# Gated adjacency mixing followed by a group-routed mixture-of-experts layer

A Trainium2 kernel in raw Bass, and a series of changes to it. Each change is traced through the code, then its result is given.

The kernel adds a gated sigmoid-adjacency term to `x`, normalises the rows, scores the experts, picks six per token through group selection, and sorts the token-expert pairs into 128-row tiles of one expert each. Shared experts run first over `J` token tiles; the routed loop then runs `TILES` tiles through a ring of `RING` = 4 slots. In the routed loop `gpsimd` gathers rows into `xg` and scatter-accumulates `y` into two DRAM buffers, `tensor` transposes and multiplies, `scalar` applies Silu and scales by the routing weight, and `vector` gates and copies. Each hand-over is a counted semaphore such as `s_gath`, `s_xT`, `s_y`, `s_yc` and `s_add`. At the end `sync` loads both sums, `vector` adds them to `xs`, and each batch is stored.

## The inputs

The reference program's inputs, by name, type and shape:

~~~text
x: float32 [4, 256, 256]
ctx_512: float32 [4, 256, 64]
g_xattn: float32 [1]
g_ffn: float32 [1]
L0_xattn_W: float32 [1, 128]
L0_xattn_b: float32 [1]
L0_ffn_w_router: float32 [256, 32]
L0_ffn_corr_bias: float32 [32]
L0_ffn_gate_w: float32 [32, 256, 176]
L0_ffn_up_w: float32 [32, 256, 176]
L0_ffn_down_w: float32 [32, 176, 256]
L0_ffn_sh_gate_w: float32 [256, 352]
L0_ffn_sh_up_w: float32 [256, 352]
L0_ffn_sh_down_w: float32 [352, 256]
~~~

## The kernel

This version passes the check below.

~~~python
from contextlib import ExitStack
import concourse.bass as bass
from concourse import mybir
F32 = mybir.dt.float32
BF16 = mybir.dt.bfloat16
I32 = mybir.dt.int32
ALU = mybir.AluOpType
ACT = mybir.ActivationFunctionType
P = 128
P_ASEM = 0.6
EPS = 1e-5
TOPK = 6
GROUPS = 8
TOPK_GROUPS = 4
RING = 4
ABSENT = -3.0e38
CHOSEN = 3.0e38
BARRED = -1.0e30
def gated_xattn_moe(nc, x, ctx, g_xattn, g_ffn, w_adj, b_adj, w_router, corr_bias, gate_w, up_w, down_w,
                    sh_gate_w, sh_up_w, sh_down_w, out):
    B, N, H = x.shape
    D = ctx.shape[2]
    E, _, M = gate_w.shape
    T = B * N
    J = T // P
    HALVES = N // P
    K = H // P
    M2 = M - P
    SH = sh_gate_w.shape[1] // M
    PER = E // GROUPS
    PAIRS = T * TOPK
    TILES = (PAIRS - E) // P + E
    TILES += -TILES % RING
    ROW = H + E
    UNITS = J * SH
    with ExitStack() as stack:
        def sb(name, shape, dt=F32):
            return stack.enter_context(nc.sbuf_tensor(name, shape, dt))
        def bank(name):
            return stack.enter_context(nc.psum_tensor(name, [P, 512], F32))
        def sem(name):
            return stack.enter_context(nc.semaphore(name))
        rows_dram = nc.dram_tensor("rows_dram", [T + P, ROW], F32, kind="Internal").ap()
        slots_dram = nc.dram_tensor("slots_dram", [P * TILES, 1], I32, kind="Internal").ap()
        sums_dram = [nc.dram_tensor(f"sum{i}_dram", [T + P, H], F32, kind="Internal").ap() for i in range(2)]
        wgu = sb("wgu", [P, E, K, 2 * M])
        wd0 = sb("wd0", [P, E, H])
        wd1 = sb("wd1", [M2, E, H])
        sgu = sb("sgu", [P, SH, K, 2 * M])
        sd0 = sb("sd0", [P, SH, H])
        sd1 = sb("sd1", [M2, SH, H])
        xs = sb("xs", [P, J, H])
        xn = sb("xn", [P, J, H])
        xnT = sb("xnT", [P, K, T])
        ctxT = xnT[0:D, 0, :]
        ident = sb("ident", [P, P])
        before = sb("before", [P, P], BF16)
        ones = sb("ones", [P, P], BF16)
        zeros = sb("zeros", [P, ROW])
        pad_ids = sb("pad_ids", [P, TILES], I32)
        tok_ids = sb("tok_ids", [P, J], I32)
        part_i = sb("part_i", [P, 1], I32)
        part_f = sb("part_f", [P, 1])
        wij = sb("wij", [D, 2])
        wj_wide = sb("wj_wide", [D, P])
        badj = sb("badj", [P, 1])
        gates = sb("gates", [P, 2])
        tg = sb("tg", [P, 2])
        kx = sb("kx", [P, 2])
        cb = sb("cb", [P, E])
        wr = sb("wr", [P, K, E])
        stats = sb("stats", [P, J, 6])
        mv = sb("mv", [P, J, 2])
        rstd = sb("rstd", [P, J])
        power = sb("power", [P, J])
        xa = sb("xa", [P, J])
        xc = sb("xc", [P, J])
        sib = sb("sib", [P, J])
        scores = sb("scores", [P, J, E])
        gkey = sb("gkey", [P, J, GROUPS + 8 - TOPK_GROUPS])
        gmark = sb("gmark", [P, J, GROUPS + 8 - TOPK_GROUPS])
        best = sb("best", [P, J, 8])
        key = sb("key", [P, J, E + 8 - TOPK])
        mark = sb("mark", [P, J, E + 8 - TOPK])
        chosen = sb("chosen", [P, J, E])
        chosen_b = sb("chosen_b", [P, J, E], BF16)
        comb = sb("comb", [P, J, E])
        cnt_i = sb("cnt_i", [P, 2, E], I32)
        ntile = sb("ntile", [P, E])
        tend = sb("tend", [P, E])
        tbase = sb("tbase", [P, E])
        zero_e = sb("zero_e", [P, E])
        slot_i = sb("slot_i", [P, J, 8], I32)
        past = sb("past", [P, E])
        tile_e = sb("tile_e", [P, 1])
        experts = sb("experts", [1, P], I32)
        slot_ids = sb("slot_ids", [P, TILES], I32)
        idx = sb("idx", [P, 2 * RING], I32)
        wt = sb("wt", [P, RING])
        sg = sb("sg", [P, 2, M])
        h = sb("h", [P, 2, M])
        hT = sb("hT", [P, 2, 2, P])
        y = sb("y", [P, RING, H])
        xn_flat = xn[:, :, :].rearrange("p j c -> p (j c)")
        xg = xn_flat[:, 0:RING * ROW].rearrange("p (s c) -> p s c", s=RING)
        xT = xn_flat[:, RING * ROW:RING * ROW + 2 * H].rearrange("p (s k t) -> p s k t", s=2, k=K)
        ctx_sb = y[:, 0:2, :].rearrange("p a (b d) -> p (a b) d", d=D)
        sig, mix = y[:, 0:2, :], y[:, 2:4, :]
        sfc = y[:, 0, :].rearrange("p (j e) -> p j e", e=E)
        pos_i, pos_t, pos_q = (y[:, i, :].bitcast(I32).rearrange("p (j e) -> p j e", e=E) for i in (1, 2, 3))
        pair = chosen[:, :, :].rearrange("p j e -> p (j e)").rearrange("p (a b) -> p a b", a=4)
        pX = [bank(f"pX{i}") for i in range(2)]
        pG = [bank(f"pG{i}") for i in range(2)]
        pH = [bank(f"pH{i}") for i in range(2)]
        pY = [bank(f"pY{i}") for i in range(2)]
        xn_banks = [pX[0], pX[1], pY[0], pY[1]]
        pos_bank, count_bank, expert_bank = pH[0], pG[0], pG[1]
        s_x, s_ctx, s_small, s_wr = sem("s_x"), sem("s_ctx"), sem("s_small"), sem("s_wr")
        s_shw, s_expw = sem("s_shw"), sem("s_expw")
        s_const, s_clear = sem("s_const"), sem("s_clear")
        s_dve = sem("s_dve")
        s_pool = sem("s_pool")
        s_tanh, s_ctxT, s_ctxTc, s_wide, s_sj, s_sib = (sem(n) for n in
            ("s_tanh", "s_ctxT", "s_ctxTc", "s_wide", "s_sj", "s_sib"))
        s_var, s_rstd, s_sig, s_x1 = sem("s_var"), sem("s_rstd"), sem("s_sig"), sem("s_x1")
        s_xn, s_xnT, s_xnTc, s_logit, s_score = (sem(n) for n in ("s_xn", "s_xnT", "s_xnTc", "s_logit", "s_score"))
        s_chosen, s_comb, s_pos, s_slot, s_tile_e, s_eT, s_experts = (sem(n) for n in
            ("s_chosen", "s_comb", "s_pos", "s_slot", "s_tile_e", "s_eT", "s_experts"))
        s_rows, s_pads, s_scat, s_ids = sem("s_rows"), sem("s_pads"), sem("s_scat"), sem("s_ids")
        s_gu, s_silu, s_h, s_hT, s_hTc, s_y, s_yc = (sem(n) for n in
            ("s_gu", "s_silu", "s_h", "s_hT", "s_hTc", "s_y", "s_yc"))
        s_xT, s_xTc, s_wt, s_idx = sem("s_xT"), sem("s_xTc"), sem("s_wt"), sem("s_idx")
        s_go = sem("s_go")
        s_gath = [sem(f"s_gath{i}") for i in range(RING)]
        s_add = [sem(f"s_add{i}") for i in range(RING)]
        s_sums, s_fin, s_out = sem("s_sums"), sem("s_fin"), sem("s_out")
        x_rows = x.rearrange("b (h p) c -> p (b h) c", p=P)
        out_rows = out.rearrange("b (h p) c -> p (b h) c", p=P)
        block = stack.enter_context(nc.Block())
        @block.sync
        def _(sp):
            sp.dma_start(ctx_sb, ctx.rearrange("b (h p) d -> p (b h) d", p=P)).then_inc(s_ctx, 16)
            for b in range(B):
                sp.dma_start(xs[:, b * HALVES:(b + 1) * HALVES, :],
                             x_rows[:, b * HALVES:(b + 1) * HALVES, :]).then_inc(s_x, 16)
            sp.dma_start(wr[:, :, :], w_router.rearrange("(k p) e -> p k e", p=P)).then_inc(s_wr, 16)
            for s in range(SH):
                cols = slice(s * M, (s + 1) * M)
                sp.dma_start(sgu[:, s, :, 0:M], sh_gate_w[:, cols].rearrange("(k p) m -> p k m", p=P)).then_inc(s_shw, 16)
                sp.dma_start(sgu[:, s, :, M:2 * M], sh_up_w[:, cols].rearrange("(k p) m -> p k m", p=P)).then_inc(s_shw, 16)
                sp.dma_start(sd0[:, s, :], sh_down_w[s * M:s * M + P, :]).then_inc(s_shw, 16)
                sp.dma_start(sd1[:, s, :], sh_down_w[s * M + P:(s + 1) * M, :]).then_inc(s_shw, 16)
            for e in range(E):
                sp.dma_start(wgu[:, e, :, 0:M], gate_w[e].rearrange("(k p) m -> p k m", p=P)).then_inc(s_expw, 16)
                sp.dma_start(wgu[:, e, :, M:2 * M], up_w[e].rearrange("(k p) m -> p k m", p=P)).then_inc(s_expw, 16)
            for e in range(0, E, 8):
                sp.dma_start(wd0[:, e:e + 8, :], down_w[e:e + 8, 0:P, :].rearrange("e p c -> p e c")).then_inc(s_expw, 16)
                sp.dma_start(wd1[:, e:e + 8, :], down_w[e:e + 8, P:M, :].rearrange("e p c -> p e c")).then_inc(s_expw, 16)
            for s in range(RING):
                sp.wait_ge(s_add[s], 16 * (TILES // RING))
            for i, into in enumerate((xn[:, :, :], xnT[:, :, :].rearrange("p k t -> p (k t)").rearrange("p (j c) -> p j c", c=H))):
                sp.dma_start(into, sums_dram[i][0:T, :].rearrange("(j p) c -> p j c", p=P)).then_inc(s_sums, 16)
            for b in range(B):
                sp.wait_ge(s_fin, b + 1)
                sp.dma_start(out_rows[:, b * HALVES:(b + 1) * HALVES, :],
                             xs[:, b * HALVES:(b + 1) * HALVES, :]).then_inc(s_out, 16)
            sp.wait_ge(s_out, 16 * B)
        @block.gpsimd
        def _(pool):
            made = [0]
            def chain(ins):
                made[0] += 1
                ins.then_inc(s_pool, 1)
                pool.wait_ge(s_pool, made[0])
            chain(pool.memset(ident[:, :], 0.0))
            pool.affine_select(out=ident[:, :], in_=ident[:, :], compare_op=ALU.not_equal, fill=1.0,
                               base=0, pattern=[[-1, P]], channel_multiplier=1).then_inc(s_const, 1)
            pool.memset(power[:, :], -0.5)
            pool.memset(ones[:, :], 1.0).then_inc(s_const, 1)
            chain(pool.memset(before[:, :], 0.0))
            chain(pool.affine_select(out=before[:, :], in_=before[:, :], compare_op=ALU.is_ge, fill=1.0,
                                     base=0, pattern=[[-1, P]], channel_multiplier=1))
            pool.iota(part_i[:, :], pattern=[[0, 1]], base=0, channel_multiplier=1).then_inc(s_const, 1)
            pool.iota(tok_ids[:, :], pattern=[[P, J]], base=0, channel_multiplier=1)
            chain(pool.iota(pad_ids[:, :], pattern=[[0, TILES]], base=T, channel_multiplier=1))
            pool.dma_start(slots_dram.rearrange("(p t) o -> p (t o)", p=P), pad_ids[:, :]).then_inc(s_pads, 16)
            chain(pool.memset(zeros[:, :], 0.0))
            pool.dma_start(rows_dram[T:T + P, :], zeros[:, :]).then_inc(s_clear, 16)
            for s in range(2):
                for j in range(J + 1):
                    pool.dma_start(sums_dram[s][j * P:(j + 1) * P, :], zeros[:, 0:H]).then_inc(s_clear, 16)
            for n in range(2):
                pool.wait_ge(s_var, n + 1)
                pool.tensor_tensor(out=rstd[:, :], in0=rstd[:, :], in1=power[:, :], op=ALU.pow).then_inc(s_rstd, 1)
            pool.wait_ge(s_pads, 16)
            pool.wait_ge(s_slot, 1)
            for j in range(J):
                for k in range(TOPK):
                    pool.indirect_dma_start(slots_dram[:, :], bass.IndirectOffsetOnAxis(ap=slot_i[:, j, k:k + 1], axis=0),
                                            tok_ids[:, j:j + 1], None).then_inc(s_scat, 16)
            pool.wait_ge(s_scat, 16 * J * TOPK)
            pool.dma_start(slot_ids[:, :], slots_dram.rearrange("(p t) o -> p (t o)", p=P)).then_inc(s_ids, 16)
            pool.wait_ge(s_rows, 16 * (B + 1))
            pool.wait_ge(s_clear, 16 * (1 + 2 * (J + 1)))
            pool.wait_ge(s_ids, 16)
            for s in range(RING):
                chain(pool.tensor_copy(idx[:, s:s + 1], slot_ids[:, s:s + 1]))
                pool.indirect_dma_start(xg[:, s, :], None, rows_dram[:, :],
                                        bass.IndirectOffsetOnAxis(ap=idx[:, s:s + 1], axis=0)).then_inc(s_gath[s], 16)
            def turn(i, s, more, first=False):
                t = i * RING + s
                if not first:
                    pool.wait_ge(s_add[s], 16 * i)
                pool.tensor_copy(idx[:, RING + s:RING + s + 1], slot_ids[:, bass.ds(t, 1)]).then_inc(s_idx, 1)
                if more:
                    pool.wait_ge(s_xT, t + 1)
                    pool.wait_ge(s_wt, t + 1)
                    pool.tensor_copy(idx[:, s:s + 1], slot_ids[:, bass.ds(t + RING, 1)]).then_inc(s_idx, 1)
                    pool.wait_ge(s_idx, 2 * t + 2)
                    pool.sem_inc(s_go, 1)
                    pool.indirect_dma_start(xg[:, s, :], None, rows_dram[:, :],
                                            bass.IndirectOffsetOnAxis(ap=idx[:, s:s + 1], axis=0)).then_inc(s_gath[s], 16)
                else:
                    pool.wait_ge(s_idx, 2 * (TILES - RING) + s + 1)
                pool.wait_ge(s_yc, t + (J + 1))
                if s >= 2:
                    pool.wait_ge(s_add[s - 2], i * 16 + 16)
                elif not first:
                    pool.wait_ge(s_add[s + 2], i * 16)
                pool.sem_inc(s_go, 1)
                pool.indirect_dma_start(sums_dram[s % 2][:, :],
                                        bass.IndirectOffsetOnAxis(ap=idx[:, RING + s:RING + s + 1], axis=0),
                                        y[:, s, :], None, compute_op=ALU.add).then_inc(s_add[s], 16)
            for s in range(RING):
                turn(0, s, True, first=True)
            with pool.Fori(1, TILES // RING - 1) as i:
                for s in range(RING):
                    turn(i, s, True)
            for s in range(RING):
                turn(TILES // RING - 1, s, False)
        @block.scalar
        def _(act):
            for c in range(2):
                act.dma_start(wij[:, c:c + 1], w_adj[:, c * D:(c + 1) * D].rearrange("o d -> d o")).then_inc(s_small, 16)
            act.dma_start(gates[:, 0:1], g_xattn.partition_broadcast(P)).then_inc(s_small, 16)
            act.dma_start(gates[:, 1:2], g_ffn.partition_broadcast(P)).then_inc(s_small, 16)
            act.dma_start(badj[:, :], b_adj.partition_broadcast(P)).then_inc(s_small, 16)
            act.dma_start(cb[:, :], corr_bias.partition_broadcast(P)).then_inc(s_small, 16)
            act.wait_ge(s_small, 96)
            nc.scalar.activation(tg[:, :], gates[:, :], ACT.Tanh).then_inc(s_tanh, 1)
            for c in range(2):
                act.wait_ge(s_ctxT, c + 1)
                nc.scalar.activation(ctxT[:, c * 512:(c + 1) * 512], pX[c][0:D, :], ACT.Copy).then_inc(s_ctxTc, 1)
            act.wait_ge(s_sib, 1)
            for j in range(J):
                b = j // HALVES
                if j == 0:
                    act.wait_ge(s_sj, B + 1)
                if j >= 2:
                    act.wait_ge(s_x1, j - 1)
                nc.scalar.activation(sig[:, j % 2, :], pG[b // 2][:, (b % 2) * N:(b % 2 + 1) * N], ACT.Sigmoid,
                                     bias=sib[:, j:j + 1]).then_inc(s_sig, 1)
            for j in range(0, J):
                if j % HALVES == HALVES - 1:
                    b = j // HALVES
                    act.wait_ge(s_xn, j + 1)
                    act.dma_start(rows_dram[0:T, 0:H].rearrange("(j p) c -> p j c", p=P)[:, b * HALVES:(b + 1) * HALVES, :],
                                  xn[:, b * HALVES:(b + 1) * HALVES, :]).then_inc(s_rows, 16)
                act.wait_ge(s_xnT, j + 1)
                nc.scalar.activation(xnT[:, :, j * P:(j + 1) * P],
                                     xn_banks[j % 4][:, 0:K * P].rearrange("p (k t) -> p k t", k=K),
                                     ACT.Copy).then_inc(s_xnTc, 1)
            act.wait_ge(s_logit, 1)
            nc.scalar.activation(scores[:, :, :].rearrange("p j e -> p (j e)"), pH[1][:, 0:J * E],
                                 ACT.Sigmoid).then_inc(s_score, 1)
            act.wait_ge(s_comb, 1)
            act.dma_start(rows_dram[0:T, H:ROW].rearrange("(j p) c -> p j c", p=P), comb[:, :, :]).then_inc(s_rows, 16)
            def silu(n, par):
                act.wait_ge(s_gu, n + 1)
                nc.scalar.activation(sg[:, par, :], pG[par][:, 0:M], ACT.Silu).then_inc(s_silu, 1)
            for n in range(UNITS):
                silu(n, n % 2)
            def copy_xT(t, par):
                act.wait_ge(s_xT, t + 1)
                nc.scalar.activation(xT[:, par, :, :].rearrange("p k t -> p (k t)"), pX[par][:, 0:K * P],
                                     ACT.Copy).then_inc(s_xTc, 1)
            def scale_y(t, s, reused, i):
                act.wait_ge(s_y, t + (J + 1))
                act.wait_ge(s_wt, t + 1)
                if reused:
                    act.wait_ge(s_add[s], i * 16)
                nc.scalar.activation(y[:, s, :], pY[s % 2][:, 0:H], ACT.Copy, scale=wt[:, s:s + 1]).then_inc(s_yc, 1)
            copy_xT(0, 0)
            silu(UNITS, 0)
            copy_xT(1, 1)
            def turn(i, s, left, reused=True):
                t = i * RING + s
                if left > 1:
                    silu(t + (UNITS + 1), (s + 1) % 2)
                if left > 2:
                    copy_xT(t + 2, s % 2)
                scale_y(t, s, reused, i)
            for s in range(RING):
                turn(0, s, TILES, reused=False)
            with act.Fori(1, TILES // RING - 1) as i:
                for s in range(RING):
                    turn(i, s, TILES)
            for s in range(RING):
                turn(TILES // RING - 1, s, RING - s)
        @block.tensor
        def _(pe):
            pe.wait_ge(s_const, 1)
            pe.wait_ge(s_ctx, 16)
            for j in range(J):
                ins = nc.tensor.transpose(pX[j // 4][0:D, (j % 4) * P:(j % 4 + 1) * P], ctx_sb[:, j, :], ident[:, :])
                if j % 4 == 3:
                    ins.then_inc(s_ctxT, 1)
            pe.wait_ge(s_small, 96)
            pe.wait_ge(s_wide, 1)
            pe.wait_ge(s_ctxTc, 2)
            for j in range(J):
                ins = nc.tensor.matmul(pH[0][:, j:j + 1], ctxT[:, j * P:(j + 1) * P], wij[:, 0:1], start=True, stop=True)
            ins.then_inc(s_sj, 1)
            for b in range(B):
                nc.tensor.matmul(pG[b // 2][:, (b % 2) * N:(b % 2 + 1) * N], wj_wide[:, :],
                                 ctxT[:, b * N:(b + 1) * N], start=True, stop=True).then_inc(s_sj, 1)
            for j in range(J):
                pe.wait_ge(s_xn, j + 1)
                if j >= 4:
                    pe.wait_ge(s_xnTc, j - 3)
                for k in range(K):
                    ins = nc.tensor.transpose(xn_banks[j % 4][:, k * P:(k + 1) * P], xn[:, j, k * P:(k + 1) * P], ident[:, :])
                ins.then_inc(s_xnT, 1)
            pe.wait_ge(s_wr, 16)
            for j in range(J):
                pe.wait_ge(s_xnTc, j + 1)
                for k in range(K):
                    ins = nc.tensor.matmul(pH[1][:, j * E:(j + 1) * E], xnT[:, k, j * P:(j + 1) * P], wr[:, k, :],
                                           start=(k == 0), stop=(k == K - 1))
            ins.then_inc(s_logit, 1)
            pe.wait_ge(s_chosen, 1)
            pe.wait_ge(s_const, 3)
            flat = chosen_b[:, :, :].rearrange("p j e -> p (j e)")
            nc.tensor.matmul(pos_bank[:, 0:J * E], before[:, :], flat, start=True, stop=False)
            for d in range(1, J):
                nc.tensor.matmul(pos_bank[:, d * E:J * E], ones[:, :], flat[:, 0:(J - d) * E], start=False, stop=(d == J - 1))
            for j in range(J):
                ins = nc.tensor.matmul(count_bank[:, 0:E], ones[:, :], chosen_b[:, j, :], start=(j == 0), stop=(j == J - 1))
            ins.then_inc(s_pos, 1)
            pe.wait_ge(s_tile_e, 1)
            nc.tensor.transpose(expert_bank[0:1, 0:P], tile_e[:, :], ident[:, :]).then_inc(s_eT, 1)
            pe.wait_ge(s_experts, 1)
            def gate_up(n, par, left, w):
                for k in range(K):
                    ins = nc.tensor.matmul(pG[par][:, 0:2 * M], left(k), w(k), start=(k == 0), stop=(k == K - 1))
                ins.then_inc(s_gu, 1)
            def turn_h(n, par):
                pe.wait_ge(s_h, n + 1)
                nc.tensor.transpose(pH[par][:, 0:P], h[:, par, 0:P], ident[:, :])
                nc.tensor.transpose(pH[par][0:M2, P:2 * P], h[:, par, P:M], ident[:, :]).then_inc(s_hT, 1)
            def down(n, par, bank, w0, w1, start, stop):
                pe.wait_ge(s_hTc, n + 1)
                nc.tensor.matmul(bank[:, 0:H], hT[:, par, 0, :], w0, start=start, stop=False)
                ins = nc.tensor.matmul(bank[:, 0:H], hT[0:M2, par, 1, :], w1, start=False, stop=stop)
                if stop:
                    ins.then_inc(s_y, 1)
            pe.wait_ge(s_shw, 16 * 4 * SH)
            def shared_gate_up(n):
                gate_up(n, n % 2, lambda k: xnT[:, k, (n // SH) * P:(n // SH + 1) * P], lambda k: sgu[:, n % SH, k, :])
            shared_gate_up(0)
            for n in range(UNITS):
                if n + 1 < UNITS:
                    shared_gate_up(n + 1)
                turn_h(n, n % 2)
                j, part = n // SH, n % SH
                if part == 0 and j >= 2:
                    pe.wait_ge(s_yc, j - 1)
                down(n, n % 2, pY[j % 2], sd0[:, part, :], sd1[:, part, :], part == 0, part == SH - 1)
            def transpose_x(s, rounds, par):
                pe.wait_ge(s_gath[s], 16 * rounds)
                for k in range(K):
                    ins = nc.tensor.transpose(pX[par][:, k * P:(k + 1) * P], xg[:, s, k * P:(k + 1) * P], ident[:, :])
                ins.then_inc(s_xT, 1)
            def routed_gate_up(t, par, e):
                pe.wait_ge(s_xTc, t + 1)
                gate_up(None, par, lambda k: xT[:, par, k, :], lambda k: wgu[:, bass.ds(e, 1), k, :])
            pe.wait_ge(s_expw, 16 * (2 * E + 2 * (E // 8)))
            def look_up(t):
                return pe.value_load(experts[0:1, bass.ds(t, 1)], min_val=0, max_val=E - 1)
            transpose_x(0, 1, 0)
            e_now = look_up(0)
            routed_gate_up(0, 0, e_now)
            transpose_x(1, 1, 1)
            def turn(i, s, left):
                t = i * RING + s
                e = look_up(t)
                turn_h(t + UNITS, s % 2)
                if left > 1:
                    routed_gate_up(t + 1, (s + 1) % 2, look_up(t + 1))
                if left > 2:
                    transpose_x((s + 2) % RING, i + (1 if s + 2 < RING else 2), s % 2)
                pe.wait_ge(s_yc, t + (J - 1))
                down(t + UNITS, s % 2, pY[s % 2], wd0[:, bass.ds(e, 1), :], wd1[:, bass.ds(e, 1), :], True, True)
            with pe.Fori(0, TILES // RING - 1) as i:
                for s in range(RING):
                    turn(i, s, TILES)
            for s in range(RING):
                turn(TILES // RING - 1, s, RING - s)
        @block.vector
        def _(dve):
            made = [0]
            V = nc.vector
            def link(ins):
                made[0] += 1
                ins.then_inc(s_dve, 1)
                dve.wait_ge(s_dve, made[0])
            dve.wait_ge(s_small, 96)
            V.tensor_copy(wj_wide[:, :], wij[:, 1:2].to_broadcast([D, P])).then_inc(s_wide, 1)
            V.memset(gkey[:, :, :], ABSENT)
            V.memset(key[:, :, :], ABSENT)
            V.memset(zero_e[:, :], 0.0)
            dve.wait_ge(s_tanh, 1)
            V.tensor_scalar(kx[:, 0:1], tg[:, 0:1], 1.0 - P_ASEM, None, ALU.mult)
            link(V.tensor_scalar(kx[:, 1:2], tg[:, 0:1], P_ASEM, None, ALU.mult))
            def norm_stats(n):
                for j in range(J):
                    if n == 0 and j % HALVES == 0:
                        dve.wait_ge(s_x, 16 * B)
                    link(V.bn_stats(stats[:, j, :], xs[:, j, :]))
                for j in range(J):
                    ins = V.bn_aggr(mv[:, j, :], stats[:, j, :])
                link(ins)
                V.tensor_scalar(rstd[:, :], mv[:, :, 1], EPS, None, ALU.add).then_inc(s_var, 1)
                dve.wait_ge(s_rstd, n + 1)
            norm_stats(0)
            link(V.tensor_scalar(xa[:, :], rstd[:, :], kx[:, 0:1], None, ALU.mult))
            link(V.scalar_tensor_tensor(xc[:, :], mv[:, :, 0], -1.0, xa[:, :], op0=ALU.mult, op1=ALU.mult))
            link(V.tensor_scalar(xa[:, :], xa[:, :], 1.0, None, ALU.add))
            dve.wait_ge(s_sj, 1)
            V.tensor_scalar(sib[:, :], pH[0][:, 0:J], badj[:, 0:1], None, ALU.add).then_inc(s_sib, 1)
            for j in range(J):
                link(V.tensor_scalar(mix[:, j % 2, :], xs[:, j, :], xa[:, j:j + 1], xc[:, j:j + 1], ALU.mult, ALU.add))
                dve.wait_ge(s_sig, j + 1)
                V.scalar_tensor_tensor(xs[:, j, :], sig[:, j % 2, :], kx[:, 1:2], mix[:, j % 2, :],
                                       op0=ALU.mult, op1=ALU.add).then_inc(s_x1, 1)
            dve.wait_ge(s_x1, J)
            norm_stats(1)
            for j in range(J):
                V.tensor_scalar(xn[:, j, :], xs[:, j, :], mv[:, j, 0:1], rstd[:, j:j + 1],
                                ALU.subtract, ALU.mult).then_inc(s_xn, 1)
            dve.wait_ge(s_score, 1)
            link(V.tensor_tensor(sfc[:, :, :], scores[:, :, :],
                                 cb[:, :].unsqueeze(1).to_broadcast([P, J, E]), ALU.add))
            four = sfc[:, :, :].rearrange("p j (g e) -> p (j g) e", e=PER)
            V.tensor_tensor(pair[:, 0, :], four[:, :, 0], four[:, :, 1], ALU.max)
            V.tensor_tensor(pair[:, 1, :], four[:, :, 0], four[:, :, 1], ALU.min)
            V.tensor_tensor(pair[:, 2, :], four[:, :, 2], four[:, :, 3], ALU.max)
            link(V.tensor_tensor(pair[:, 3, :], four[:, :, 2], four[:, :, 3], ALU.min))
            link(V.tensor_tensor(pair[:, 1, :], pair[:, 1, :], pair[:, 3, :], ALU.max))
            link(V.tensor_tensor(pair[:, 3, :], pair[:, 0, :], pair[:, 2, :], ALU.min))
            V.tensor_tensor(pair[:, 0, :], pair[:, 0, :], pair[:, 2, :], ALU.max)
            link(V.tensor_tensor(pair[:, 1, :], pair[:, 1, :], pair[:, 3, :], ALU.max))
            link(V.tensor_tensor(gkey[:, :, 0:GROUPS], pair[:, 0, :].rearrange("p (j g) -> p j g", g=GROUPS),
                                 pair[:, 1, :].rearrange("p (j g) -> p j g", g=GROUPS), ALU.add))
            def choose(marks, keys, n, top):
                for j in range(J):
                    ins = V.max(best[:, j, :], keys[:, j, 0:n])
                link(ins)
                link(V.memset(best[:, :, top:8], ABSENT))
                for j in range(J):
                    ins = V.match_replace(out=marks[:, j, :], in_to_replace=best[:, j, :], in_values=keys[:, j, :],
                                          imm_value=CHOSEN)
                link(ins)
            choose(gmark, gkey, GROUPS, TOPK_GROUPS)
            link(V.tensor_scalar(gmark[:, :, 0:GROUPS], gmark[:, :, 0:GROUPS], CHOSEN, BARRED, ALU.is_lt, ALU.mult))
            for e in range(PER):
                ins = V.tensor_tensor(key[:, :, 0:E].rearrange("p j (g e) -> p j g e", e=PER)[:, :, :, e],
                                      sfc[:, :, :].rearrange("p j (g e) -> p j g e", e=PER)[:, :, :, e],
                                      gmark[:, :, 0:GROUPS], ALU.add)
            link(ins)
            choose(mark, key, E, TOPK)
            V.tensor_scalar(chosen_b[:, :, :], mark[:, :, 0:E], CHOSEN, None, ALU.is_equal).then_inc(s_chosen, 1)
            link(V.tensor_scalar(chosen[:, :, :], mark[:, :, 0:E], CHOSEN, None, ALU.is_equal))
            V.scalar_tensor_tensor(comb[:, :, :], scores[:, :, :], tg[:, 1:2], chosen[:, :, :],
                                   op0=ALU.mult, op1=ALU.mult).then_inc(s_comb, 1)
            dve.wait_ge(s_pos, 1)
            link(V.tensor_scalar(cnt_i[:, 0, :], count_bank[:, 0:E], float(P - 1), None, ALU.add))
            link(V.tensor_scalar(cnt_i[:, 1, :], cnt_i[:, 0, :], 7, None, ALU.logical_shift_right))
            link(V.tensor_scalar(ntile[:, :], cnt_i[:, 1, :], 1.0, None, ALU.max))
            link(V.tensor_tensor_scan(tend[:, :], ntile[:, :], zero_e[:, :], 0.0, ALU.add, ALU.add))
            link(V.tensor_tensor(tbase[:, :], tend[:, :], ntile[:, :], ALU.subtract))
            link(V.tensor_copy(pos_i[:, :, :].rearrange("p j e -> p (j e)"), pos_bank[:, 0:J * E]))
            V.tensor_scalar(pos_t[:, :, :], pos_i[:, :, :], 7, None, ALU.logical_shift_right)
            link(V.tensor_scalar(pos_q[:, :, :], pos_i[:, :, :], P - 1, None, ALU.bitwise_and))
            link(V.scalar_tensor_tensor(mark[:, :, 0:E], pos_q[:, :, :], float(TILES), pos_t[:, :, :],
                                        op0=ALU.mult, op1=ALU.add))
            link(V.tensor_tensor(mark[:, :, 0:E], mark[:, :, 0:E], tbase[:, :].unsqueeze(1).to_broadcast([P, J, E]), ALU.add))
            link(V.scalar_tensor_tensor(mark[:, :, 0:E], mark[:, :, 0:E], 1.0, chosen[:, :, :], op0=ALU.add, op1=ALU.mult))
            for j in range(J):
                ins = V.max(best[:, j, :], mark[:, j, 0:E])
            link(ins)
            V.tensor_scalar(slot_i[:, :, :], best[:, :, :], -1.0, None, ALU.add).then_inc(s_slot, 1)
            dve.wait_ge(s_const, 3)
            link(V.tensor_copy(part_f[:, :], part_i[:, :]))
            link(V.tensor_scalar(past[:, :], tend[:, :], part_f[:, 0:1], None, ALU.is_le))
            link(V.reduce_sum(tile_e[:, :], past[:, :], axis=mybir.AxisListType.X))
            V.tensor_scalar(tile_e[:, :], tile_e[:, :], float(E - 1), None, ALU.min).then_inc(s_tile_e, 1)
            dve.wait_ge(s_eT, 1)
            V.tensor_copy(experts[0:1, :], expert_bank[0:1, 0:P]).then_inc(s_experts, 1)
            dve.wait_ge(s_experts, 1)
            def gate(n, par):
                dve.wait_ge(s_silu, n + 1)
                V.tensor_tensor(h[:, par, :], sg[:, par, :], pG[par][:, M:2 * M], ALU.mult).then_inc(s_h, 1)
            def copy_hT(n, par):
                dve.wait_ge(s_hT, n + 1)
                V.tensor_copy(hT[:, par, 0, :], pH[par][:, 0:P])
                V.tensor_copy(hT[0:M2, par, 1, :], pH[par][0:M2, P:2 * P]).then_inc(s_hTc, 1)
            gate(0, 0)
            for n in range(UNITS):
                if n + 1 < UNITS:
                    gate(n + 1, (n + 1) % 2)
                if n >= 2:
                    dve.wait_ge(s_y, n // SH - 1 if n % SH == 0 else (n - 1) // SH)
                copy_hT(n, n % 2)
                if n % SH == SH - 1:
                    j = n // SH
                    dve.wait_ge(s_y, j + 1)
                    V.scalar_tensor_tensor(xs[:, j, :], pY[j % 2][:, 0:H], tg[:, 1:2], xs[:, j, :],
                                           op0=ALU.mult, op1=ALU.add).then_inc(s_yc, 1)
            def copy_weight(t, s, rounds):
                e = dve.value_load(experts[0:1, bass.ds(t, 1)], min_val=0, max_val=E - 1)
                dve.wait_ge(s_gath[s], 16 * rounds)
                V.tensor_copy(wt[:, s:s + 1], xg[:, s, bass.ds(e + H, 1)]).then_inc(s_wt, 1)
            copy_weight(0, 0, 1)
            gate(UNITS, 0)
            copy_weight(1, 1, 1)
            def turn(i, s, left, first=False):
                t = i * RING + s
                if not first or s >= 2:
                    dve.wait_ge(s_y, t + (J - 1))
                copy_hT(t + UNITS, s % 2)
                if left > 1:
                    gate(t + (UNITS + 1), (s + 1) % 2)
                if left > 2:
                    if not first or s >= 2:
                        dve.wait_ge(s_yc, t + (J - 1))
                    copy_weight(t + 2, (s + 2) % RING, i + (1 if s + 2 < RING else 2))
            for s in range(RING):
                turn(0, s, TILES, first=True)
            with dve.Fori(1, TILES // RING - 1) as i:
                for s in range(RING):
                    turn(i, s, TILES)
            for s in range(RING):
                turn(TILES // RING - 1, s, RING - s)
            dve.wait_ge(s_sums, 32)
            dve.wait_ge(s_yc, J + TILES)
            second = xnT[:, :, :].rearrange("p k t -> p (k t)").rearrange("p (j c) -> p j c", c=H)
            for b in range(B):
                js = slice(b * HALVES, (b + 1) * HALVES)
                link(V.tensor_tensor(xn[:, js, :], xn[:, js, :], second[:, js, :], ALU.add))
                V.tensor_tensor(xs[:, js, :], xs[:, js, :], xn[:, js, :], ALU.add).then_inc(s_fin, 1)
_INS = ['x', 'ctx_512', 'g_xattn', 'g_ffn', 'L0_xattn_W', 'L0_xattn_b', 'L0_ffn_w_router', 'L0_ffn_corr_bias',
        'L0_ffn_gate_w', 'L0_ffn_up_w', 'L0_ffn_down_w', 'L0_ffn_sh_gate_w', 'L0_ffn_sh_up_w', 'L0_ffn_sh_down_w']
_OUTS = [((4, 256, 256), 'float32')]
def kernel(**inputs):
    import numpy as _np
    import concourse.bacc as _bacc
    from concourse import mybir as _mybir
    from concourse.bass_utils import run_bass_kernel_spmd as _run
    nc = _bacc.Bacc("TRN2", target_bir_lowering=False, num_devices=1)
    arrays, args = {}, []
    for name in _INS:
        a = _np.ascontiguousarray(inputs[name])
        arrays[f"in_{name}_dram"] = a
        args.append(nc.dram_tensor(f"in_{name}_dram", a.shape, _mybir.dt.from_np(a.dtype), kind="ExternalInput").ap())
    for i, (shape, dtype) in enumerate(_OUTS):
        dt = _mybir.dt.from_np(_np.dtype(dtype))
        args.append(nc.dram_tensor(f"out_{i}_dram", shape, dt, kind="ExternalOutput").ap())
    gated_xattn_moe(nc, *args)
    r = _run(nc, [arrays], core_ids=[0])
    got = tuple(r.results[0][f"out_{i}_dram"] for i in range(len(_OUTS)))
    return got[0]
~~~

## The check

Each version is built for the chip and then run in the instruction-level simulator with its race detector on. The run must end, and the outputs must be finite and agree with the reference within bounds. A version can fail by a data race (a PSUM bank conflict among them), a semaphore race, a deadlock, NaN or inf, wrong values, a read of memory that it has not written, or a refusal by the build. The simulator fills memory that was never written with NaN and refuses most reads of bytes that still belong to an earlier tile.

## Change 1, to the kernel above

~~~diff
--- before.py
+++ after.py
@@ -42,7 +42,7 @@
             return stack.enter_context(nc.semaphore(name))
         rows_dram = nc.dram_tensor("rows_dram", [T + P, ROW], F32, kind="Internal").ap()
         slots_dram = nc.dram_tensor("slots_dram", [P * TILES, 1], I32, kind="Internal").ap()
-        sums_dram = [nc.dram_tensor(f"sum{i}_dram", [T + P, H], F32, kind="Internal").ap() for i in range(2)]
+        sums_dram = [nc.dram_tensor(f"sum{i}_dram", [T + P, H], F32, kind="Internal").ap() for i in range(RING)]
         wgu = sb("wgu", [P, E, K, 2 * M])
         wd0 = sb("wd0", [P, E, H])
         wd1 = sb("wd1", [M2, E, H])
@@ -104,6 +104,9 @@
         xn_flat = xn[:, :, :].rearrange("p j c -> p (j c)")
         xg = xn_flat[:, 0:RING * ROW].rearrange("p (s c) -> p s c", s=RING)
         xT = xn_flat[:, RING * ROW:RING * ROW + 2 * H].rearrange("p (s k t) -> p s k t", s=2, k=K)
+        wide = [xnT[:, :, :].rearrange("p k t -> p (k t)")] + [
+            wgu[:, a:a + 3, :, :].rearrange("p e k m -> p (e k m)")[:, 0:J * H] for a in (0, 3)]
+        sums = [xn[:, :, :]] + [w.rearrange("p (j c) -> p j c", c=H) for w in wide]
         ctx_sb = y[:, 0:2, :].rearrange("p a (b d) -> p (a b) d", d=D)
         sig, mix = y[:, 0:2, :], y[:, 2:4, :]
         sfc = y[:, 0, :].rearrange("p (j e) -> p j e", e=E)
@@ -133,7 +136,8 @@
         s_go = sem("s_go")
         s_gath = [sem(f"s_gath{i}") for i in range(RING)]
         s_add = [sem(f"s_add{i}") for i in range(RING)]
-        s_sums, s_fin, s_out = sem("s_sums"), sem("s_fin"), sem("s_out")
+        s_sums = [sem(f"s_sums{b}") for b in range(B)]
+        s_fin, s_out = sem("s_fin"), sem("s_out")
         x_rows = x.rearrange("b (h p) c -> p (b h) c", p=P)
         out_rows = out.rearrange("b (h p) c -> p (b h) c", p=P)
         block = stack.enter_context(nc.Block())
@@ -158,8 +162,10 @@
                 sp.dma_start(wd1[:, e:e + 8, :], down_w[e:e + 8, P:M, :].rearrange("e p c -> p e c")).then_inc(s_expw, 16)
             for s in range(RING):
                 sp.wait_ge(s_add[s], 16 * (TILES // RING))
-            for i, into in enumerate((xn[:, :, :], xnT[:, :, :].rearrange("p k t -> p (k t)").rearrange("p (j c) -> p j c", c=H))):
-                sp.dma_start(into, sums_dram[i][0:T, :].rearrange("(j p) c -> p j c", p=P)).then_inc(s_sums, 16)
+            for b in range(B):
+                js = slice(b * HALVES, (b + 1) * HALVES)
+                for i, into in enumerate(sums):
+                    sp.dma_start(into[:, js, :], sums_dram[i][0:T, :].rearrange("(j p) c -> p j c", p=P)[:, js, :]).then_inc(s_sums[b], 16)
             for b in range(B):
                 sp.wait_ge(s_fin, b + 1)
                 sp.dma_start(out_rows[:, b * HALVES:(b + 1) * HALVES, :],
@@ -201,7 +207,7 @@
             pool.wait_ge(s_scat, 16 * J * TOPK)
             pool.dma_start(slot_ids[:, :], slots_dram.rearrange("(p t) o -> p (t o)", p=P)).then_inc(s_ids, 16)
             pool.wait_ge(s_rows, 16 * (B + 1))
-            pool.wait_ge(s_clear, 16 * (1 + 2 * (J + 1)))
+            pool.wait_ge(s_clear, 16 * (1 + RING))
             pool.wait_ge(s_ids, 16)
             for s in range(RING):
                 chain(pool.tensor_copy(idx[:, s:s + 1], slot_ids[:, s:s + 1]))
@@ -223,12 +229,8 @@
                 else:
                     pool.wait_ge(s_idx, 2 * (TILES - RING) + s + 1)
                 pool.wait_ge(s_yc, t + (J + 1))
-                if s >= 2:
-                    pool.wait_ge(s_add[s - 2], i * 16 + 16)
-                elif not first:
-                    pool.wait_ge(s_add[s + 2], i * 16)
                 pool.sem_inc(s_go, 1)
-                pool.indirect_dma_start(sums_dram[s % 2][:, :],
+                pool.indirect_dma_start(sums_dram[s][:, :],
                                         bass.IndirectOffsetOnAxis(ap=idx[:, RING + s:RING + s + 1], axis=0),
                                         y[:, s, :], None, compute_op=ALU.add).then_inc(s_add[s], 16)
             for s in range(RING):
@@ -552,13 +554,13 @@
                     turn(i, s, TILES)
             for s in range(RING):
                 turn(TILES // RING - 1, s, RING - s)
-            dve.wait_ge(s_sums, 32)
-            dve.wait_ge(s_yc, J + TILES)
-            second = xnT[:, :, :].rearrange("p k t -> p (k t)").rearrange("p (j c) -> p j c", c=H)
             for b in range(B):
                 js = slice(b * HALVES, (b + 1) * HALVES)
-                link(V.tensor_tensor(xn[:, js, :], xn[:, js, :], second[:, js, :], ALU.add))
-                V.tensor_tensor(xs[:, js, :], xs[:, js, :], xn[:, js, :], ALU.add).then_inc(s_fin, 1)
+                dve.wait_ge(s_sums[b], 16 * RING)
+                V.tensor_tensor(sums[0][:, js, :], sums[0][:, js, :], sums[1][:, js, :], ALU.add)
+                link(V.tensor_tensor(sums[2][:, js, :], sums[2][:, js, :], sums[3][:, js, :], ALU.add))
+                link(V.tensor_tensor(xs[:, js, :], xs[:, js, :], sums[0][:, js, :], ALU.add))
+                V.tensor_tensor(xs[:, js, :], xs[:, js, :], sums[2][:, js, :], ALU.add).then_inc(s_fin, 1)
 _INS = ['x', 'ctx_512', 'g_xattn', 'g_ffn', 'L0_xattn_W', 'L0_xattn_b', 'L0_ffn_w_router', 'L0_ffn_corr_bias',
         'L0_ffn_gate_w', 'L0_ffn_up_w', 'L0_ffn_down_w', 'L0_ffn_sh_gate_w', 'L0_ffn_sh_up_w', 'L0_ffn_sh_down_w']
 _OUTS = [((4, 256, 256), 'float32')]
~~~

The change gives each ring slot its own `sums_dram` buffer, drops the waits between alternate scatters, lowers the `s_clear` threshold, and adds the four sums per batch, two of them loaded into `wgu`. Two things are to be checked: whether all rows of all four `sums_dram` buffers are zeroed before `gpsimd` accumulates into them, and whether `wgu` has had its last matmul read before `sums` loads overwrite it.

After the diff `sums_dram` has `RING` = 4 buffers. The scatter in `turn` writes `sums_dram[s][:, :]` for `s` from 0 to 3 with `compute_op=ALU.add`, so it reads each destination row first. The zero fills still stand under `for s in range(2):` and `for j in range(J + 1):`, nine for `sums_dram[0]` and nine for `sums_dram[1]`. `pool.wait_ge(s_clear, 16 * (1 + RING))` asks for 80 of the 304 counts that nineteen clears post. None of those counts stands for buffer 2 or 3, whose first write is an accumulate.

For `wgu`, the last tile's `routed_gate_up` precedes its `down` on PE, and the Trainium skill's "TensorE: Matmul & The Clock Gate" has matmuls complete in program order. `s_y`, `s_yc` and `s_add[3]` follow, and `sp` waits for every `s_add` before it loads. That place holds.

Memory never written is NaN, and NaN plus `y` is NaN. The rows that `sp` loads from `sums_dram[2]` are therefore all NaN.

Verdict: it produces NaN or inf.

Result: the version produced NaN or inf.

~~~text
NonfiniteError: sum2_dram has 65536 nan elements, 100%
~~~

## Change 2, to the kernel above

~~~diff
--- before.py
+++ after.py
@@ -217,17 +217,17 @@
                     pool.wait_ge(s_wt, t + 1)
                     pool.tensor_copy(idx[:, s:s + 1], slot_ids[:, bass.ds(t + RING, 1)]).then_inc(s_idx, 1)
                     pool.wait_ge(s_idx, 2 * t + 2)
-                    pool.sem_inc(s_go, 1)
+                    pool.wait_ge(s_ids, 16)
                     pool.indirect_dma_start(xg[:, s, :], None, rows_dram[:, :],
                                             bass.IndirectOffsetOnAxis(ap=idx[:, s:s + 1], axis=0)).then_inc(s_gath[s], 16)
                 else:
                     pool.wait_ge(s_idx, 2 * (TILES - RING) + s + 1)
-                pool.wait_ge(s_yc, t + (J + 1))
+                pool.wait_ge(s_yc, t + (UNITS + 1))
                 if s >= 2:
                     pool.wait_ge(s_add[s - 2], i * 16 + 16)
                 elif not first:
                     pool.wait_ge(s_add[s + 2], i * 16)
-                pool.sem_inc(s_go, 1)
+                pool.wait_ge(s_ids, 16)
                 pool.indirect_dma_start(sums_dram[s % 2][:, :],
                                         bass.IndirectOffsetOnAxis(ap=idx[:, RING + s:RING + s + 1], axis=0),
                                         y[:, s, :], None, compute_op=ALU.add).then_inc(s_add[s], 16)
@@ -254,8 +254,8 @@
             act.wait_ge(s_sib, 1)
             for j in range(J):
                 b = j // HALVES
-                if j == 0:
-                    act.wait_ge(s_sj, B + 1)
+                if j % HALVES == 0:
+                    act.wait_ge(s_sj, b + 2)
                 if j >= 2:
                     act.wait_ge(s_x1, j - 1)
                 nc.scalar.activation(sig[:, j % 2, :], pG[b // 2][:, (b % 2) * N:(b % 2 + 1) * N], ACT.Sigmoid,
~~~

The change replaces both `s_go` increments with waits on `s_ids`, bases the scatter's `s_yc` threshold on `UNITS` instead of `J`, and lets each batch's sigmoids start at `s_sj` of `b + 2`. Two things are to be checked: whether sigmoid reads of `pG[b // 2]` are ordered against matmuls into that bank, and whether `s_yc` can reach `t + (UNITS + 1)` before the scatter it gates.

PE writes batch `b` into `pG[b // 2][:, (b % 2) * N:(b % 2 + 1) * N]`. With `N` = 256, batches 0 and 1 fill the two halves of `pG[0]`, one 2 KiB bank, on all 128 partitions. `s_sj` gets 1 from the `pH[0]` matmuls and then 1 per batch. At `j` = 0 `act.wait_ge(s_sj, b + 2)` asks for 2, which batch 0's matmul supplies. ACT then reads columns 0 to 255 while batch 1's matmul, whose count is the third, may be writing columns 256 to 511. ACT asks for 3 only at `j` = 2.

The Trainium skill's "PSUM — Partial Sum Buffer" counts two engines on one bank and quadrant as a collision even on disjoint columns. The sigmoid's read and that matmul's write are unordered: a data race.

The `s_yc` threshold is a second fault. `scale_y` of tile 4 waits for the first scatter's `s_add[0]`, so `s_yc` ends at 8 + 4 = 12 or below, under `UNITS + 1` for any `SH` above 1. That stall lies in the routed loop, after the sigmoids, so the race is met first.

Verdict: it fails with a data race.

Result: the version failed with a data race.

~~~text
PsumBankConflict: PSUM bank conflict (core 0): Activation READ(pG0) and the earlier PE WRITE(pG0) both use PSUM bank 2, partitions 0-31, and nothing orders them: the earlier instruction is PE instruction #18 and engine Activation is only synchronized with PE instructions through #17. Two engines may not access one 2048-byte PSUM bank within the same 32-partition quadrant at the same time, reads included and whether or not their bytes overlap (here partitions 0-127 on PE and 0-127 on Activation): the bank is one single-ported RAM per partition and the hardware does not arbitrate. On trn2 the NEFF runs to completion and NRT reports TRAINIUM_NC_ERROR_TYPE_PSUM_COLLISION (NRT_EXEC_COMPLETED_WITH_ERR, code 1004), a colliding read can return corrupted data and a colliding Activation or DVE write is mostly dropped; measured for every pairing of a PE write, an Activation read or write and a DVE read or write in one block, clean across quadrants and across banks. Order the two with a semaphore wait, or put them on different banks. (neuron-cc's scheduler fences such pairs, in a pass concourse does not run; Tile serializes the accesses to each PSUM bank.)
[cut]
~~~

## Change 3, to the kernel above

This one passes the check and is taken as given; a later change starts from it.

~~~diff
--- before.py
+++ after.py
@@ -130,7 +130,6 @@
         s_gu, s_silu, s_h, s_hT, s_hTc, s_y, s_yc = (sem(n) for n in
             ("s_gu", "s_silu", "s_h", "s_hT", "s_hTc", "s_y", "s_yc"))
         s_xT, s_xTc, s_wt, s_idx = sem("s_xT"), sem("s_xTc"), sem("s_wt"), sem("s_idx")
-        s_go = sem("s_go")
         s_gath = [sem(f"s_gath{i}") for i in range(RING)]
         s_add = [sem(f"s_add{i}") for i in range(RING)]
         s_sums, s_fin, s_out = sem("s_sums"), sem("s_fin"), sem("s_out")
@@ -217,7 +216,6 @@
                     pool.wait_ge(s_wt, t + 1)
                     pool.tensor_copy(idx[:, s:s + 1], slot_ids[:, bass.ds(t + RING, 1)]).then_inc(s_idx, 1)
                     pool.wait_ge(s_idx, 2 * t + 2)
-                    pool.sem_inc(s_go, 1)
                     pool.indirect_dma_start(xg[:, s, :], None, rows_dram[:, :],
                                             bass.IndirectOffsetOnAxis(ap=idx[:, s:s + 1], axis=0)).then_inc(s_gath[s], 16)
                 else:
@@ -227,7 +225,6 @@
                     pool.wait_ge(s_add[s - 2], i * 16 + 16)
                 elif not first:
                     pool.wait_ge(s_add[s + 2], i * 16)
-                pool.sem_inc(s_go, 1)
                 pool.indirect_dma_start(sums_dram[s % 2][:, :],
                                         bass.IndirectOffsetOnAxis(ap=idx[:, RING + s:RING + s + 1], axis=0),
                                         y[:, s, :], None, compute_op=ALU.add).then_inc(s_add[s], 16)
~~~

## Change 4, to the kernel above

~~~diff
--- before.py
+++ after.py
@@ -201,7 +201,7 @@
             pool.wait_ge(s_scat, 16 * J * TOPK)
             pool.dma_start(slot_ids[:, :], slots_dram.rearrange("(p t) o -> p (t o)", p=P)).then_inc(s_ids, 16)
             pool.wait_ge(s_rows, 16 * (B + 1))
-            pool.wait_ge(s_clear, 16 * (1 + 2 * (J + 1)))
+            pool.wait_ge(s_clear, 16 * (1 + RING))
             pool.wait_ge(s_ids, 16)
             for s in range(RING):
                 chain(pool.tensor_copy(idx[:, s:s + 1], slot_ids[:, s:s + 1]))
~~~

The change lowers the `s_clear` count that `gpsimd` waits for before the routed phase from `16 * (1 + 2 * (J + 1))` to `16 * (1 + RING)`. Two things are to be checked: whether the zero rows `rows_dram[T:T + P, :]` have landed before a gather reads them, and whether every zero fill of both `sums_dram` buffers has landed before a scatter accumulates into it.

The clears are one DMA for `rows_dram[T:T + P, :]` and 2 × 9 for `sums_dram`: nineteen DMAs and 304 counts on `s_clear`. The new threshold is 80, so it is reached, and by itself it does not cover all nineteen. All of them are issued from Pool ahead of the slot scatters and ahead of the load `pool.dma_start(slot_ids[:, :], ...)` that raises `s_ids`.

The Trainium skill's "DMA: Bandwidth & Descriptors" gives the order. A DMA from Pool has all 16 engines post a +1 whatever its shape, each engine consumes its ring in order, and each +1 is a strongly ordered write that lands only after every earlier write from that engine. `s_ids` at 16 therefore means that each engine has landed its share of all nineteen clears.

`pool.wait_ge(s_ids, 16)` stands directly after the lowered wait and before the first gather from `rows_dram`, so the zero rows are in place. The scatters in `turn` come later in Pool's program, behind the same wait, so every row of both `sums_dram` buffers is zero when accumulation starts.

Verdict: it passes the check.

Result: the version passed the check.

## Change 5, to the kernel above

~~~diff
--- before.py
+++ after.py
@@ -222,7 +222,7 @@
                                             bass.IndirectOffsetOnAxis(ap=idx[:, s:s + 1], axis=0)).then_inc(s_gath[s], 16)
                 else:
                     pool.wait_ge(s_idx, 2 * (TILES - RING) + s + 1)
-                pool.wait_ge(s_yc, t + (J + 1))
+                pool.wait_ge(s_yc, t + (UNITS + 1))
                 if s >= 2:
                     pool.wait_ge(s_add[s - 2], i * 16 + 16)
                 elif not first:
~~~

The change raises the `s_yc` threshold before each accumulating scatter from `t + (J + 1)` to `t + (UNITS + 1)`. Two things are to be checked: whether the increments of `s_yc` made by `vector` and by `scale_y` can reach that threshold without the scatter it gates, and whether at that threshold `y[:, s, :]` holds tile `t` when the scatter reads it.

`s_yc` gets `J` = 8 increments from `vector` and then one per tile from `scale_y`. For any `SH` above 1, which the flags `part == 0` and `part == SH - 1` serve, `UNITS` is at least 16. The first scatter then waits for at least 17, nine scaled tiles. By then Pool has issued five gathers: four ahead of the loop and tile 4's. Tile 5's gather belongs to the next `turn`, behind this wait.

PE, in its turn for `t` = 3, calls `transpose_x` for slot 1 and waits for `s_gath[1]` of 32, which stands at 16, so `s_xT` stays at 5. ACT's turn for `t` = 3 runs `copy_xT(t + 2, s % 2)`, which needs 6, ahead of its `scale_y`. Three tiles are scaled and `s_yc` stops at 11. Pool waits for ACT, ACT for PE, and PE for the gather that Pool has yet to issue.

As for `y[:, s, :]`, `act.wait_ge(s_add[s], i * 16)` keeps tile 4 out of slot 0 until this scatter ends. The data would be right, but the same line caps `s_yc` at 12.

Verdict: it deadlocks.

Result: the version deadlocked.

~~~text
DeadlockException: Deadlock detected!
simulate(): machine quiescent with 10 timeline(s) still parked — deadlock:
  Core 0: PL waits for ACT, ACT waits for PE, PE waits for PL.
  The program has branches, so an instruction said to be still to come may never run.
  Core 0: PL is stuck at I-379 (EventSemaphore, just before kernel.py:231): s_yc (Sem142) is 11 and must be >= 17. ACT I-733 (Activation, kernel.py:292) would add 1, but comes 2 instructions after I-730, where ACT is stuck; 8 more instructions would add to it.
  Core 0: ACT is stuck at I-730 (Activation, kernel.py:285): s_xT (Sem143) is 5 and must be >= 6. PE I-1161 (Matmult, kernel.py:382) adds 1 on each pass of its loop, and PE is stuck in that loop at I-1347; 5 more instructions would add to it.
[cut]
~~~

## Change 6, on top of change 3

~~~diff
--- before.py
+++ after.py
@@ -216,15 +216,17 @@
                     pool.wait_ge(s_wt, t + 1)
                     pool.tensor_copy(idx[:, s:s + 1], slot_ids[:, bass.ds(t + RING, 1)]).then_inc(s_idx, 1)
                     pool.wait_ge(s_idx, 2 * t + 2)
+                    pool.wait_ge(s_ids, 16)
                     pool.indirect_dma_start(xg[:, s, :], None, rows_dram[:, :],
                                             bass.IndirectOffsetOnAxis(ap=idx[:, s:s + 1], axis=0)).then_inc(s_gath[s], 16)
                 else:
                     pool.wait_ge(s_idx, 2 * (TILES - RING) + s + 1)
-                pool.wait_ge(s_yc, t + (J + 1))
+                pool.wait_ge(s_yc, t + (UNITS + 1))
                 if s >= 2:
                     pool.wait_ge(s_add[s - 2], i * 16 + 16)
                 elif not first:
                     pool.wait_ge(s_add[s + 2], i * 16)
+                pool.wait_ge(s_ids, 16)
                 pool.indirect_dma_start(sums_dram[s % 2][:, :],
                                         bass.IndirectOffsetOnAxis(ap=idx[:, RING + s:RING + s + 1], axis=0),
                                         y[:, s, :], None, compute_op=ALU.add).then_inc(s_add[s], 16)
~~~

The change adds a wait on `s_ids` before the gather and before the scatter in `turn`, and bases the scatter's `s_yc` threshold on `UNITS` instead of `J`. Two things are to be checked: whether `s_ids` is at 16 and stays there through every `turn`, and whether `s_yc` can reach `t + (UNITS + 1)` while `scale_y` itself waits on `s_add`.

`s_ids` is raised by the one DMA that fills `slot_ids`, with `.then_inc(s_ids, 16)`. Pool already passes `pool.wait_ge(s_ids, 16)` before its first gather, and the count stays at 16, so both added waits pass in every `turn`.

`s_yc` starts the routed phase at `J` = 8 and rises by one per `scale_y`. With `SH` above 1, which `n % SH` is written for, the first scatter asks for `UNITS + 1`, at least 17. `scale_y` of tile 4 reuses slot 0 and waits for `s_add[0]` of 16, which that same scatter posts. This alone holds `s_yc` to 12.

The engines park one tile earlier. Pool, held at the `s_yc` wait, has gathered tiles 0 to 4, so `s_gath[1]` is 16. PE's `transpose_x` for tile 5 wants 32 and leaves `s_xT` at 5. ACT's `copy_xT` for tile 5 wants 6 and stands before `scale_y` of tile 3, so `s_yc` rests at 8 + 3 = 11. Pool waits for ACT, ACT for PE, PE for Pool.

Verdict: it deadlocks.

Result: the version deadlocked.

~~~text
DeadlockException: Deadlock detected!
simulate(): machine quiescent with 10 timeline(s) still parked — deadlock:
  Core 0: PL waits for ACT, ACT waits for PE, PE waits for PL.
  The program has branches, so an instruction said to be still to come may never run.
  Core 0: PL is stuck at I-379 (EventSemaphore, just before kernel.py:230): s_yc (Sem142) is 11 and must be >= 17. ACT I-733 (Activation, kernel.py:291) would add 1, but comes 2 instructions after I-730, where ACT is stuck; 8 more instructions would add to it.
  Core 0: ACT is stuck at I-730 (Activation, kernel.py:284): s_xT (Sem143) is 5 and must be >= 6. PE I-1161 (Matmult, kernel.py:381) adds 1 on each pass of its loop, and PE is stuck in that loop at I-1347; 5 more instructions would add to it.
[cut]
~~~
